# Adjacency-masked graph attention layers followed by a normalised graph convolution

A Trainium2 kernel in raw Bass, and a series of changes to it. Each change is traced through the code, then its result is given.

The loop indices fix the sizes: `CHUNKS` is 8, `PIECES` 4, `TILES` 32, N 4096 and D 256, so one 512-column PSUM bank holds two projected tiles. The vector and scalar engines first normalise `x`, and each attention layer then projects `h`, forms scores chunk by chunk, exponentiates and masks them, and accumulates a residual update per row tile. The last layer's `x1` is normalised again, scaled by the inverse root of the vertex degree, turned, and multiplied by `w_conv` into `wh_hi` and `wh_lo`, after which one of two branches multiplies by the adjacency: `exact` uses a stored bf16 copy and `general` uses the float32 matrix. Each engine runs its own program, PSUM banks and two-slot SBUF buffers are shared under several names, and explicit semaphores with running counts order every hand-over.

## The inputs

The reference program's inputs, by name, type and shape:

~~~text
x: float32 [4096, 256]
adj: float32 [4096, 4096]
L0_gnn_W_stack: float32 [2, 256, 512]
L1_gnn_weight: float32 [256, 256]
~~~

## The kernel

This version passes the check below. Parts that the changes do not touch are left out, as marked.

~~~python
from contextlib import ExitStack
import concourse.bass as bass
from concourse import mybir
def gnn_kernel(nc, x, adj, w_stack, w_conv, out):
    f32 = mybir.dt.float32
    f32r = mybir.dt.float32r
    bf16 = mybir.dt.bfloat16
    ALU = mybir.AluOpType
    ACT = mybir.ActivationFunctionType
    AX = mybir.AxisListType
    ds = bass.ds
    P = 128
    N, D = x.shape
    LAYERS = w_stack.shape[0]
    TILES = N // P
    DH = D // P
    CW = 512
    CHUNKS = N // CW
    TPC = CW // P
    AW = 1024
    PIECES = N // AW
    CPP = AW // CW
    GROUPS = 4
    TPG = TILES // GROUPS
    EPS = 1e-5
    SLOPE = 0.01
    LEAD = 2
    COUNT_OWN_AT = (1, 3)
    COUNT_AT = (5, 7)
    COMPARE_AT = (0, 1, 3, 5)
# ... lines 31 to 33 left out
    with ctx:
        def sem(name):
            return ctx.enter_context(nc.semaphore(name))
        h_dram = nc.dram_tensor("h_dram", ((LAYERS + 1) * N, D), f32).ap()
        x1_dram = nc.dram_tensor("x1_dram", (N, D), f32).ap()
        adj_bf_dram = nc.dram_tensor("adj_bf_dram", (PIECES, N, AW), bf16).ap()
        wht_dram = nc.dram_tensor("wht_dram", (TILES * P, 2 * DH * P), f32).ap()
        def sb(name, shape, dt, scope=ctx):
            return scope.enter_context(nc.sbuf_tensor(name, shape, dt))
# ... lines 43 to 81 left out
        S = sb("S", [P, 2, N], f32, attn_scope)
# ... lines 83 to 97 left out
        adj_t = sb("adj_t", [P, 2, TILES, P], bf16, conv_scope)
        v_raw = sb("v_raw", [P, DH, D], f32, conv_scope)
        v_hi = sb("v_hi", [P, DH, D], f32r, conv_scope)
        v_lo = sb("v_lo", [P, DH, D], f32r, conv_scope)
        gch = sb("gch", [P, 2, TPC, D], f32, conv_scope)
        gt_hi = sb("gt_hi", [P, 2, DH, CW], f32r, conv_scope)
        gt_lo = sb("gt_lo", [P, 2, DH, CW], f32r, conv_scope)
        adj_tile = sb("adj_tile", [P, 2, N], f32, conv_scope)
        conv_y = sb("conv_y", [P, 3, D], f32, conv_scope)
        conv_out = sb("conv_out", [P, 2, D], f32, conv_scope)
        conv_scope.close()
        bank = [ctx.enter_context(nc.psum_tensor(f"bank{b}", [P, CW], f32)) for b in range(8)]
        SCORE_BANKS, TURN_BANKS, ACC_BANKS = bank[0:4], bank[4:6], bank[6:8]
        HT_BANKS, WH_BANKS, WS_BANKS, NAT_BANKS = bank[0:2], bank[2:4], bank[4:6], bank[6:8]
        G_BANKS = bank[2:4], bank[4:6]
        ident_zeroed, ident_ready = sem("ident_zeroed"), sem("ident_ready")
        x_landed = [sem(f"x_landed{g}") for g in range(GROUPS)]
        x1_landed = [sem(f"x1_landed{i}") for i in range(CHUNKS)]
        x1_ready, x1_stored = sem("x1_ready"), [sem(f"x1_stored{p}") for p in range(2)]
        stats_ready, tile_stats_ready = sem("stats_ready"), sem("tile_stats_ready")
# ... lines 118 to 120 left out
        adj_t_landed, adj_t_copied = [sem(f"adj_t_landed{p}") for p in range(2)], sem("adj_t_copied")
        radicand_ready, root_ready, ln_step = sem("radicand_ready"), sem("root_ready"), sem("ln_step")
        ln_coef_ready, h0_ready = sem("ln_coef_ready"), sem("h0_ready")
        w_landed, w_hi_ready, w_lo_ready = sem("w_landed"), sem("w_hi_ready"), sem("w_lo_ready")
        hch_landed = [sem(f"hch_landed{p}") for p in range(2)]
        ht_turned, ht_hi_ready, ht_lo_ready = sem("ht_turned"), sem("ht_hi_ready"), sem("ht_lo_ready")
        proj_made, proj_hi_ready, proj_lo_ready = sem("proj_made"), sem("proj_hi_ready"), sem("proj_lo_ready")
        nat_turned, nat_hi_copied, nat_lo_copied = sem("nat_turned"), sem("nat_hi_copied"), sem("nat_lo_copied")
        wt_stored = [sem(f"wt_stored{p}") for p in range(2)]
        wht_landed = [sem(f"wht_landed{p}") for p in range(2)]
        hres_landed = [sem(f"hres_landed{p}") for p in range(2)]
        adj_landed = [sem(f"adj_landed{q}") for q in range(PIECES)]
        scores_made, scores_copied, neg_max_ready = sem("scores_made"), sem("scores_copied"), sem("neg_max_ready")
        exp_done, masked, deg_counted = sem("exp_done"), sem("masked"), sem("deg_counted")
        turned, pt_hi_ready, pt_lo_ready = sem("turned"), sem("pt_hi_ready"), sem("pt_lo_ready")
        accumulated, acc_free = sem("accumulated"), sem("acc_free")
        row_sum_ready, inv_sum_ready, h_next_ready, tile_finished = sem("row_sum_ready"), sem("inv_sum_ready"), sem("h_next_ready"), sem("tile_finished")
        h_stored = [sem(f"h_stored{p}") for p in range(2)]
        v_landed, v_hi_ready, v_lo_ready = sem("v_landed"), sem("v_hi_ready"), sem("v_lo_ready")
        gch_ready, gt_turned = sem("gch_ready"), sem("gt_turned")
        gt_hi_ready, gt_lo_ready = sem("gt_hi_ready"), sem("gt_lo_ready")
        conv_proj_made, conv_proj_hi, conv_proj_lo = sem("conv_proj_made"), sem("conv_proj_hi"), sem("conv_proj_lo")
        adj_tile_landed = [sem(f"adj_tile_landed{p}") for p in range(2)]
        conv_step, conv_out_ready = sem("conv_step"), sem("conv_out_ready")
        out_stored = [sem(f"out_stored{p}") for p in range(2)]
        CONV = LAYERS * TILES
        H0_STORES = 16 * CHUNKS // 2
        PAIR = 2
        def first(i):
            return isinstance(i, int) and i == 0
        def rows(ap, start, tiles):
            return ap[ds(start, tiles * P), :].rearrange("(t p) d -> p t d", p=P)
        def three_passes(pe, acc, stationary, moving, start, stop):
            (s_hi, s_lo), (m_hi, m_lo) = stationary, moving
            pe.matmul(acc, s_hi, m_hi, start=start, stop=False)
            pe.matmul(acc, s_hi, m_lo, start=False, stop=False)
            return pe.matmul(acc, s_lo, m_hi, start=False, stop=stop)
        def by_adjacency(engine, exact, general):
            engine.wait_ge(flag_ready, 1)
            changed = engine.value_load(inexact_flag[0:1, 0:1], min_val=0, max_val=AW)
            with engine.If(changed == 1):
                exact()
            with engine.Else():
                general()
        block = ctx.enter_context(nc.Block())
        @block.sync
        def _(sp):
            for g in range(GROUPS):
                sp.dma_start(x_all[:, g * TPG:(g + 1) * TPG, :],
                             rows(x, g * TPG * P, TPG)).then_inc(x_landed[g], 16)
            with sp.Fori(0, LAYERS) as l:
                def load_chunk(i, par, i2=None):
                    if i2 is not None:
                        sp.wait_ge(h_stored[par], l * (16 * TILES // 2) + i2 * 16 + 16)
                    sp.dma_start(hch[:, par], rows(h_dram, l * N + i * CW, TPC)
                                 ).then_inc(hch_landed[par], 16)
                for p in range(2):
                    sp.wait_ge(h_stored[p], l * (H0_STORES - 16 + 16 * TILES // 2) + 16)
                    sp.wait_ge(x1_stored[p], l * (16 * TILES // 2) + 16)
                sp.dma_start(w_raw[:], w_rows[ds(l * D, D), :].rearrange("(k p) n -> p k n", p=P)
                             ).then_inc(w_landed, 16)
                def load_adj(t, q):
                    sp.dma_start(adj_ring[:, q, :], adj[ds(t * P, P), q * AW:(q + 1) * AW]
                                 ).then_inc(adj_landed[q], 16)
                def load_wht(t, par):
                    sp.dma_start(wht[:, par].rearrange("p a b n -> p (a b n)").bitcast(f32),
                                 wht_dram[ds(t * P, P), :]).then_inc(wht_landed[par], 16)
                def load_hres(t, par):
                    sp.dma_start(h_res[:, par, :], h_dram[ds(l * N + t * P, P), :]
                                 ).then_inc(hres_landed[par], 16)
                    sp.dma_start(x_in[:, par, :], x[ds(t * P, P), :]).then_inc(hres_landed[par], 16)
                def store_bf(t, q):
                    sp.wait_ge(deg_counted, (l * TILES + t) * CHUNKS + (q + 1) * CPP)
                    sp.dma_start(adj_bf_dram[q, ds(t * P, P), :], adj_bf[:, q % 2, :]
                                 ).then_inc(bf_stored[q % 2], 16)
# ... lines 196 to 207 left out
                for q in range(PIECES):
                    load_adj(0, q)
                def proj_step(i, par, i2, more):
                    store_wt(i, par)
                    if more:
                        sp.wait_ge(ht_turned, (l * CHUNKS + i) * DH + DH)
                        load_chunk(i + 2, par, i2 + 1)
                with sp.Fori(0, CHUNKS // 2 - 1) as i2:
                    for par in range(2):
                        proj_step(i2 * 2 + par, par, i2, True)
                for par in range(2):
                    proj_step(CHUNKS - PAIR + par, par, None, False)
                for p in range(2):
                    sp.wait_ge(wt_stored[p], (l + 1) * (16 * 2 * DH * CHUNKS // 2))
# ... lines 222 to 249 left out
            for p in range(2):
                sp.wait_ge(x1_stored[p], LAYERS * (16 * TILES // 2) + 16 - 16 * TPC // 2)
            def load_x1(i):
                sp.dma_start(x1[:, i * TPC:(i + 1) * TPC, :], rows(x1_dram, i * CW, TPC)
                             ).then_inc(x1_landed[i], 16)
            load_x1(0)
            sp.dma_start(v_raw[:], w_conv.rearrange("(k p) n -> p k n", p=P)).then_inc(v_landed, 16)
            for i in range(1, CHUNKS - 1):
                load_x1(i)
            def load_turned(t, par, q):
                sp.dma_start_transpose(adj_t[:, par, q * AW // P:(q + 1) * AW // P, :],
                                       adj_bf_dram[q, ds(t * P, P), :]).then_inc(adj_t_landed[par], 16)
# ... lines 262 to 272 left out
            def conv_exact():
                with sp.Fori(0, TILES // 2 - 1) as t2:
                    for par in range(2):
                        for q in range(PIECES):
                            sp.wait_ge(adj_t_copied, (t2 * 2 + par) * PIECES + q + 1)
                            load_turned(t2 * 2 + par + PAIR, par, q)
            def conv_general():
                for par in range(2):
                    sp.dma_start(adj_tile[:, par, :], adj[par * P:(par + 1) * P, :]
                                 ).then_inc(adj_tile_landed[par], 16)
                with sp.Fori(0, TILES // 2 - 1) as t2:
                    for par in range(2):
                        sp.wait_ge(turned, (CONV + t2 * 2 + par) * CHUNKS + CHUNKS)
                        sp.dma_start(adj_tile[:, par, :], adj[ds((t2 * 2 + par + PAIR) * P, P), :]
                                     ).then_inc(adj_tile_landed[par], 16)
# ... lines 288 to 312 left out
        def _(act):
            for g in range(GROUPS):
                grp = slice(g * TPG, (g + 1) * TPG)
                act.wait_ge(radicand_ready, g + 1)
                act.activation(root[:, 0, grp], radicand[:, 0, grp], ACT.Sqrt).then_inc(root_ready, 1)
                act.wait_ge(ln_coef_ready, g + 1)
                for par in range(2):
                    chunk = g * 2 + par
                    with act.Fori(chunk * TPC, (chunk + 1) * TPC) as t:
                        act.activation(x_all[:, ds(t, 1), :], x_all[:, ds(t, 1), :], ACT.Relu,
                                       bias=ln_bias[:, ds(t, 1)], scale=ln_scale[:, ds(t, 1)]
                                       ).then_inc(h0_ready, 1)
                    act.wait_ge(h0_ready, (chunk + 1) * TPC)
                    if g > 0:
                        act.wait_ge(h_stored[par], g * 16)
                    act.dma_start(rows(h_dram, chunk * CW, TPC), x_all[:, chunk * TPC:(chunk + 1) * TPC, :]
                                  ).then_inc(h_stored[par], 16)
            def turned_hi(n, par):
                act.wait_ge(turned, n + 1)
                act.copy(pt_hi[:, par, :], TURN_BANKS[par][:, :]).then_inc(pt_hi_ready, 1)
            with act.Fori(0, LAYERS) as l:
                act.wait_ge(w_landed, (l + 1) * 16)
                act.copy(w_hi[:], w_raw[:]).then_inc(w_hi_ready, 1)
                def ht_hi_part(i, par):
                    for half in range(DH):
                        act.wait_ge(ht_turned, (l * CHUNKS + i) * DH + half + 1)
                        act.copy(ht_hi[:, par, half, :], HT_BANKS[half][:, :]).then_inc(ht_hi_ready, 1)
                def proj_hi_part(i, par, i2, m):
                    act.wait_ge(proj_made, (l * CHUNKS + i) * 4 + m + 1)
                    if m < DH:
                        if m == 0 and not first(i2):
                            act.wait_ge(wt_stored[par], (l * (CHUNKS // 2) + i2) * (16 * 2 * DH))
                        act.copy(wt_hi[:, par, m, :], WH_BANKS[m][:, :]).then_inc(proj_hi_ready, 1)
                    else:
                        act.copy(ws_hi[:, m - DH, ds(i * CW, CW)], WS_BANKS[m - DH][:, :]
                                 ).then_inc(proj_hi_ready, 1)
                def proj_step(i, par, i2, more):
                    for m in range(3):
                        proj_hi_part(i, par, i2, m)
# ... lines 352 to 365 left out
                for par in range(2):
                    proj_step(CHUNKS - PAIR + par, par, CHUNKS // 2 - 1, par == 0)
                def exp_chunk(t, par, c):
                    g = l * TILES + t
                    if c == 0:
                        act.wait_ge(neg_max_ready, g + 1)
                    s = S[:, par, c * CW:(c + 1) * CW]
                    act.activation(s, s, ACT.Exp, bias=neg_max[:, par:par + 1],
                                   accum_out=exp_sum[:, par, c:c + 1]).then_inc(exp_done, 1)
                def count_degree(t, q):
                    g = l * TILES + t
                    act.wait_ge(adj_landed[q], (g + 1) * 16)
                    if not (first(t) and q < 2):
                        act.wait_ge(compared, g * CHUNKS + (q - 1) * CPP)
                        act.wait_ge(bf_stored[q % 2], g * (16 * PIECES // 2) + (q // 2) * 16)
# ... lines 381 to 383 left out
                def store_h(t, par):
                    act.wait_ge(h_next_ready, l * TILES + t + 1)
                    act.dma_start(h_dram[ds((l + 1) * N + t * P, P), :], h_next[:, par, :]
                                  ).then_inc(h_stored[par], 16)
                    act.wait_ge(x1_ready, l * TILES + t + 1)
                    act.dma_start(x1_dram[ds(t * P, P), :], x1_out[:, par, :]).then_inc(x1_stored[par], 16)
                def step(t, par, more, before):
                    n = (l * TILES + t) * CHUNKS
                    for c in range(CHUNKS):
                        if c < CHUNKS - 1:
                            turned_hi(n + c + 1, (c + 1) % 2)
                        elif more:
                            turned_hi(n + CHUNKS, 0)
                        if c < 4:
                            exp_chunk(t, par, c + 4)
                        if more and c >= 6:
                            exp_chunk(t + 1, 1 - par, 2 * (c - 6))
                            exp_chunk(t + 1, 1 - par, 2 * (c - 6) + 1)
                        if more and c in COUNT_AT:
                            count_degree(t + 1, COUNT_AT.index(c))
                        if c in COUNT_OWN_AT:
                            count_degree(t, 2 + COUNT_OWN_AT.index(c))
                        if c == 2 and before:
                            store_h(t - 1, 1 - par)
                act.wait_ge(scores_made, l * (TILES * CHUNKS) + 1)
                for q in range(2):
                    count_degree(0, q)
                for c in range(4):
                    exp_chunk(0, 0, c)
                turned_hi(l * TILES * CHUNKS, 0)
                for par in range(2):
                    step(par, par, True, par == 1)
                with act.Fori(1, TILES // 2 - 1) as t2:
                    for par in range(2):
                        step(t2 * 2 + par, par, True, True)
                for par in range(2):
                    step(TILES - PAIR + par, par, par == 0, True)
                act.wait_ge(compared, (l + 1) * (TILES * CHUNKS))
                for p in range(2):
                    act.wait_ge(bf_stored[p], (l + 1) * (16 * TILES * PIECES // 2))
                act.wait_ge(x1_ready, (l + 1) * TILES)
                store_h(TILES - 1, 1)
            def normalise(i, par):
                for j in range(TPC):
                    act.activation(gch[:, par, j, :], x1[:, ds(i * TPC + j, 1), :], ACT.Relu,
                                   bias=ln_bias[:, ds(i * TPC + j, 1)],
                                   scale=ln_scale[:, ds(i * TPC + j, 1)]).then_inc(gch_ready, 1)
            act.wait_ge(radicand_ready, GROUPS + 1)
            act.activation(root[:], radicand[:], ACT.Sqrt).then_inc(root_ready, 1)
            act.wait_ge(ln_coef_ready, GROUPS + 1)
            for i in range(CHUNKS):
                act.wait_ge(x1_landed[i], 16)
                if i < PAIR:
                    normalise(i, i)
            act.wait_ge(v_landed, 16)
            act.copy(v_hi[:], v_raw[:]).then_inc(v_hi_ready, 1)
            def gt_hi_part(i, par):
                for half in range(DH):
                    act.wait_ge(gt_turned, i * DH + half + 1)
                    act.copy(gt_hi[:, par, half, :], HT_BANKS[half][:, :]).then_inc(gt_hi_ready, 1)
            def conv_proj_step(i, par, more):
                if more >= 1:
                    gt_hi_part(i + 1, 1 - par)
                if more == 2:
                    normalise(i + 2, par)
                for b in range(2):
                    act.wait_ge(conv_proj_made, i * 2 + b + 1)
                    act.copy(wh_hi[:, ds(i * TPC + 2 * b, 2), :],
                             G_BANKS[par][b][:, :].rearrange("p (t d) -> p t d", d=D)).then_inc(conv_proj_hi, 1)
            gt_hi_part(0, 0)
            with act.Fori(0, CHUNKS // 2 - 1) as i2:
                for par in range(2):
                    conv_proj_step(i2 * 2 + par, par, 2)
            for par in range(2):
                conv_proj_step(CHUNKS - PAIR + par, par, 1 - par)
            def store_out(t, par):
                act.wait_ge(conv_out_ready, t + 1)
                act.dma_start(out[ds(t * P, P), :], conv_out[:, par, :]).then_inc(out_stored[par], 16)
            def copy_turned(t, par, t2, q):
                if q == 0:
                    act.wait_ge(adj_t_landed[par], (t2 + 1) * (16 * PIECES))
                act.wait_ge(accumulated, CONV * CHUNKS + (t * PIECES + q - 1) * CPP)
                act.copy(pt[:, q % 2].rearrange("p a (j n) -> p (a j) n", n=P),
                         adj_t[:, par, q * AW // P:(q + 1) * AW // P, :]).then_inc(adj_t_copied, 1)
            def exact_step(t, par, t2, more, before):
                for q in range(PIECES):
                    copy_turned(t, par, t2, q)
                    if q == 2 and before:
                        store_out(t - 1, 1 - par)
            def general_step(t, par, t2, more, before):
                for c in range(CHUNKS):
                    if c < CHUNKS - 1 or more:
                        turned_hi((CONV + t) * CHUNKS + c + 1, (c + 1) % 2)
                    if c == 3 and before:
                        store_out(t - 1, 1 - par)
            def over_tiles(step):
                for par in range(2):
                    step(par, par, 0, True, par == 1)
                with act.Fori(1, TILES // 2 - 1) as t2:
                    for par in range(2):
                        step(t2 * 2 + par, par, t2, True, True)
                for par in range(2):
                    step(TILES - PAIR + par, par, TILES // 2 - 1, par == 0, True)
                store_out(TILES - 1, 1)
            def conv_general():
                turned_hi(CONV * CHUNKS, 0)
                over_tiles(general_step)
            by_adjacency(act, lambda: over_tiles(exact_step), conv_general)
        @block.vector
        def _(dve):
            done = [0]
            def ln_link(ins):
                done[0] += 1
                ins.then_inc(ln_step, 1)
                dve.wait_ge(ln_step, done[0])
            def coefficients(n, tiles, conv):
                mean_e, mean_o, sq_e, sq_o = (stats[:, tiles, s] for s in (1, 4, 2, 5))
                var = variance[:, tiles]
                ln_link(dve.tensor_tensor(mean2[:, tiles], mean_e, mean_o, ALU.add))
                ln_link(dve.tensor_tensor(var, mean_e, mean_o, ALU.subtract))
                ln_link(dve.scalar_tensor_tensor(var, var, D / 4, var, ALU.mult, ALU.mult))
                ln_link(dve.tensor_tensor(var, var, sq_e, ALU.add))
                ln_link(dve.tensor_tensor(var, var, sq_o, ALU.add))
                kinds = slice(0, 2) if conv else slice(0, 1)
                if conv:
                    degree = radicand[:, 1, tiles]
                    ln_link(dve.tensor_reduce(degree, deg_part[:, tiles, :], AX.X, ALU.add))
                    ln_link(dve.tensor_scalar(degree, degree, 1.0, None, ALU.add))
                dve.tensor_scalar(radicand[:, 0, tiles], var, 1.0 / D, EPS, ALU.mult, ALU.add).then_inc(radicand_ready, 1)
                dve.wait_ge(radicand_ready, n)
                dve.wait_ge(root_ready, n)
                r, a, f = inv_root[:, kinds, tiles], radicand[:, kinds, tiles], root[:, kinds, tiles]
                ln_link(dve.reciprocal(r, f))
                ln_link(dve.scalar_tensor_tensor(f, r, -0.5, r, ALU.mult, ALU.mult))
                ln_link(dve.tensor_tensor(f, f, a, ALU.mult))
                ln_link(dve.scalar_tensor_tensor(r, f, 1.5, r, ALU.add, ALU.mult))
                if conv:
                    ln_link(dve.tensor_tensor(ln_scale[:, tiles], inv_root[:, 0, tiles], inv_root[:, 1, tiles],
                                              ALU.mult))
                else:
                    ln_link(dve.tensor_copy(ln_scale[:, tiles], inv_root[:, 0, tiles]))
                dve.scalar_tensor_tensor(ln_bias[:, tiles], mean2[:, tiles], -0.5, ln_scale[:, tiles], ALU.mult,
                                         ALU.mult).then_inc(ln_coef_ready, 1)
            for g in range(GROUPS):
                dve.wait_ge(x_landed[g], 16)
                with dve.Fori(g * TPG, (g + 1) * TPG) as t:
                    dve.bn_stats(stats[:, ds(t, 1), :], x_all[:, ds(t, 1), :]).then_inc(stats_ready, 1)
                dve.wait_ge(stats_ready, (g + 1) * TPG)
                coefficients(g + 1, slice(g * TPG, (g + 1) * TPG), False)
            dve.memset(inexact[:, 0:PIECES], 0.0).then_inc(acc_free, 2)
# ... lines 534 to 536 left out
            def turned_lo(n, par):
                dve.wait_ge(turned, n + 1)
                dve.wait_ge(pt_hi_ready, n + 1)
                dve.tensor_tensor(pt_lo[:, par, :], TURN_BANKS[par][:, :], pt_hi[:, par, :].bitcast(f32),
                                  ALU.subtract).then_inc(pt_lo_ready, 1)
            with dve.Fori(0, LAYERS) as l:
# ... lines 543 to 545 left out
                def ht_lo_part(i, par):
                    for half in range(DH):
                        dve.wait_ge(ht_hi_ready, (l * CHUNKS + i) * DH + half + 1)
                        dve.tensor_tensor(ht_lo[:, par, half, :], HT_BANKS[half][:, :],
                                          ht_hi[:, par, half, :].bitcast(f32), ALU.subtract
                                          ).then_inc(ht_lo_ready, 1)
                def proj_lo_part(i, par, m):
                    dve.wait_ge(proj_hi_ready, (l * CHUNKS + i) * 4 + m + 1)
                    if m < DH:
                        dst, src, hi = wt_lo[:, par, m, :], WH_BANKS[m], wt_hi[:, par, m, :]
                    else:
                        dst, src, hi = (ws_lo[:, m - DH, ds(i * CW, CW)], WS_BANKS[m - DH],
                                        ws_hi[:, m - DH, ds(i * CW, CW)])
                    dve.tensor_tensor(dst, src[:, :], hi.bitcast(f32), ALU.subtract).then_inc(proj_lo_ready, 1)
# ... lines 560 to 576 left out
                def copy_scores(t, par, c):
# ... lines 578 to 582 left out
                    if c == CHUNKS - 1:
                        dve.wait_ge(scores_copied, n + 1)
                        dve.tensor_reduce(neg_max[:, par:par + 1], chunk_max[:, par, :], AX.X, ALU.max,
                                          negate=True).then_inc(neg_max_ready, 1)
                def sum_rows(t, par):
                    g = l * TILES + t
                    dve.wait_ge(exp_done, (g + 1) * CHUNKS)
                    dve.tensor_reduce(row_sum[:, par:par + 1], exp_sum[:, par, :], AX.X, ALU.add
                                      ).then_inc(row_sum_ready, 1)
                    dve.wait_ge(row_sum_ready, g + 1)
                    dve.reciprocal(inv_sum[:, par:par + 1], row_sum[:, par:par + 1]).then_inc(inv_sum_ready, 1)
                def finish_tile(t, par, t2):
                    g = l * TILES + t
                    dve.wait_ge(accumulated, (g + 1) * CHUNKS)
                    dve.wait_ge(inv_sum_ready, g + 1)
                    dve.wait_ge(hres_landed[par], (l * (TILES // 2) + t2 + 1) * 32)
                    dve.scalar_tensor_tensor(y_sum[:], ACC_BANKS[par][:, 0:D], inv_sum[:, par:par + 1],
                                             h_res[:, par, :], ALU.mult, ALU.add).then_inc(acc_free, 1)
                    dve.wait_ge(acc_free, g + 3)
                    dve.wait_ge(h_stored[par], (l * (TILES // 2) + t2) * 16 + H0_STORES)
                    dve.scalar_tensor_tensor(h_next[:, par, :], y_sum[:], SLOPE, y_sum[:], ALU.mult,
                                             ALU.max).then_inc(h_next_ready, 1)
                    dve.wait_ge(h_next_ready, g + 1)
                    if not first(t2):
                        dve.wait_ge(x1_stored[par], (l * (TILES // 2) + t2) * 16 + 16)
                    dve.tensor_tensor(x1_out[:, par, :], x_in[:, par, :], h_next[:, par, :], ALU.add
                                      ).then_inc(x1_ready, 1)
                    dve.wait_ge(x1_ready, g + 1)
                    dve.bn_stats(stats[:, ds(t, 1), :], x1_out[:, par:par + 1, :]).then_inc(tile_finished, 1)
                def compare(t, q):
                    n = (l * TILES + t) * CHUNKS + (q + 1) * CPP
                    dve.wait_ge(deg_counted, n)
                    dve.wait_ge(masked, n)
                    piece = adj_ring[:, q, :]
                    dve.scalar_tensor_tensor(piece, piece, 1.0, adj_bf[:, q % 2, :], ALU.mult, ALU.not_equal,
                                             accum_out=inexact[:, ds(t * PIECES + q, 1)]
                                             ).then_inc(compared, CPP)
                def step(t, par, t2, more, before):
                    n = (l * TILES + t) * CHUNKS
                    for c in range(CHUNKS):
                        if more >= 1 and c < last_step_c:
                            copy_scores(t + 1, 1 - par, c + LEAD)
                        if more == 2 and c >= last_step_c:
                            copy_scores(t + 2, par, c - last_step_c)
                        if c < CHUNKS - 1 or more:
                            turned_lo(n + c + 1, (c + 1) % 2)
                        if c == 0 and before:
                            finish_tile(t - 1, 1 - par, t2 if par else t2 - 1)
                        if c == 4:
                            sum_rows(t, par)
                        if c in COMPARE_AT:
                            compare(t, COMPARE_AT.index(c))
                for c in range(CHUNKS):
                    copy_scores(0, 0, c)
                for c in range(LEAD):
                    copy_scores(1, 1, c)
                turned_lo(l * TILES * CHUNKS, 0)
                for t in range(2 * PAIR):
                    step(t, t % 2, t // 2, 2, t > 0)
                with dve.Fori(2, TILES // 2 - 1) as t2:
                    for par in range(2):
                        step(t2 * 2 + par, par, t2, 2, True)
                for par in range(2):
                    step(TILES - PAIR + par, par, TILES // 2 - 1, 1 - par, True)
                finish_tile(TILES - 1, 1, TILES // 2 - 1)
            dve.wait_ge(tile_finished, LAYERS * TILES + 1)
            coefficients(GROUPS + 1, slice(0, TILES), True)
            dve.wait_ge(v_hi_ready, 1)
            dve.tensor_tensor(v_lo[:], v_raw[:], v_hi[:].bitcast(f32), ALU.subtract).then_inc(v_lo_ready, 1)
            dve.wait_ge(compared, LAYERS * TILES * CHUNKS)
            dve.tensor_reduce(inexact_row[:], inexact[:], AX.X, ALU.max).then_inc(inexact_row_ready, 1)
            dve.wait_ge(inexact_most_ready, 1)
            dve.tensor_copy(inexact_flag[:], inexact_most[:]).then_inc(flag_ready, 1)
            def gt_lo_part(i, par):
                for half in range(DH):
                    dve.wait_ge(gt_hi_ready, i * DH + half + 1)
                    dve.tensor_tensor(gt_lo[:, par, half, :], HT_BANKS[half][:, :],
                                      gt_hi[:, par, half, :].bitcast(f32), ALU.subtract
                                      ).then_inc(gt_lo_ready, 1)
            def conv_proj_step(i, par, more):
                if more:
                    gt_lo_part(i + 1, 1 - par)
                for b in range(2):
                    dve.wait_ge(conv_proj_hi, i * 2 + b + 1)
                    dve.tensor_tensor(wh_lo[:, ds(i * TPC + 2 * b, 2), :],
                                      G_BANKS[par][b][:, :].rearrange("p (t d) -> p t d", d=D),
                                      wh_hi[:, ds(i * TPC + 2 * b, 2), :].bitcast(f32),
                                      ALU.subtract).then_inc(conv_proj_lo, 1)
            gt_lo_part(0, 0)
            with dve.Fori(0, CHUNKS // 2 - 1) as i2:
                for par in range(2):
                    conv_proj_step(i2 * 2 + par, par, True)
            for par in range(2):
                conv_proj_step(CHUNKS - PAIR + par, par, par == 0)
            def finish_out(t, par, t2):
                dve.wait_ge(accumulated, (CONV + t + 1) * CHUNKS)
# ... lines 679 to 691 left out
            def exact_step(t, par, t2, more, before):
                if before:
                    finish_out(t - 1, 1 - par, t2 if par else t2 - 1)
            def general_step(t, par, t2, more, before):
                for c in range(CHUNKS):
                    if c < CHUNKS - 1 or more:
                        turned_lo((CONV + t) * CHUNKS + c + 1, (c + 1) % 2)
                    if c == 1 and before:
                        finish_out(t - 1, 1 - par, t2 if par else t2 - 1)
            def over_tiles(step):
                for t in range(2 * PAIR):
                    step(t, t % 2, t // 2, True, t > 0)
                with dve.Fori(2, TILES // 2 - 1) as t2:
                    for par in range(2):
                        step(t2 * 2 + par, par, t2, True, True)
                for par in range(2):
                    step(TILES - PAIR + par, par, TILES // 2 - 1, par == 0, True)
                finish_out(TILES - 1, 1, TILES // 2 - 1)
            def conv_general():
                turned_lo(CONV * CHUNKS, 0)
                over_tiles(general_step)
            by_adjacency(dve, lambda: over_tiles(exact_step), conv_general)
        @block.tensor
        def _(pe):
            def turn(par, c, src):
                b = c % 2
                for j in range(TPC):
                    ins = pe.transpose(TURN_BANKS[b][:, j * P:(j + 1) * P],
                                       src[:, par, c * CW + j * P:c * CW + (j + 1) * P], ident[:])
                ins.then_inc(turned, 1)
# ... lines 722 to 734 left out
            with pe.Fori(0, LAYERS) as l:
                def turn_h(i, par, i2):
                    pe.wait_ge(hch_landed[par], (l * (CHUNKS // 2) + i2 + 1) * 16)
                    if not first(i):
                        pe.wait_ge(ht_lo_ready, (l * CHUNKS + i) * DH)
# ... lines 740 to 760 left out
                def proj_step(i, par, i2, more):
                    G = l * CHUNKS + i
# ... lines 763 to 786 left out
                for par in range(2):
                    proj_step(CHUNKS - PAIR + par, par, CHUNKS // 2 - 1, par == 0)
                def make_scores(t, par, c, t2, wait=True):
                    n = (l * TILES + t) * CHUNKS + c
                    if wait:
# ... lines 792 to 801 left out
                def step(t, par, t2, more):
                    g = l * TILES + t
                    n = g * CHUNKS
                    for c in range(CHUNKS):
                        if more >= 1 and c < last_step_c:
                            make_scores(t + 1, 1 - par, c + LEAD, t2 + par)
                        if more == 2 and c >= last_step_c:
                            make_scores(t + 2, par, c - last_step_c, t2 + 1)
                        if c < CHUNKS - 1:
                            pe.wait_ge(masked, n + c + 2)
                            turn(par, c + 1, S)
                        elif more:
                            pe.wait_ge(masked, n + CHUNKS + 1)
                            turn(1 - par, 0, S)
                        multiply(n + c, par, c, g)
# ... lines 817 to 831 left out
            def turn_g(i, par):
                pe.wait_ge(gch_ready, (i + 1) * TPC)
                if not first(i):
                    pe.wait_ge(gt_lo_ready, i * DH)
                for half in range(DH):
                    for j in range(TPC):
                        ins = pe.transpose(HT_BANKS[half][:, j * P:(j + 1) * P],
                                           gch[:, par, j, half * P:(half + 1) * P], ident[:])
                    ins.then_inc(gt_turned, 1)
            def conv_proj_step(i, par, more):
                if more:
                    turn_g(i + 1, 1 - par)
                pe.wait_ge(gt_lo_ready, (i + 1) * DH)
                if not (isinstance(i, int) and i < 2):
                    pe.wait_ge(conv_proj_lo, (i - 1) * 2)
                for j in range(TPC):
                    for half in range(DH):
                        col = slice(j * P, (j + 1) * P)
                        ins = three_passes(pe, G_BANKS[par][j // 2][:, (j % 2) * D:(j % 2 + 1) * D],
                                           (gt_hi[:, par, half, col], gt_lo[:, par, half, col]),
                                           (v_hi[:, half, :], v_lo[:, half, :]), half == 0, half == DH - 1)
                    if j % 2:
                        ins.then_inc(conv_proj_made, 1)
            turn_g(0, 0)
            pe.wait_ge(v_lo_ready, 1)
            for par in range(2):
                conv_proj_step(par, par, True)
            with pe.Fori(1, CHUNKS // 2 - 1) as i2:
                for par in range(2):
                    conv_proj_step(i2 * 2 + par, par, True)
            for par in range(2):
                conv_proj_step(CHUNKS - PAIR + par, par, par == 0)
            def multiply_exact(t, par, q):
                if q == 0:
                    pe.wait_ge(acc_free, CONV + t + 1)
                pe.wait_ge(adj_t_copied, t * PIECES + q + 1)
                acc = ACC_BANKS[par][:, 0:D]
                for j in range(AW // P):
                    k = q * (AW // P) + j
                    turned_tile = pt[:, q % 2, j // TPC, (j % TPC) * P:(j % TPC + 1) * P]
                    pe.matmul(acc, turned_tile, wh_hi[:, k, :], start=k == 0, stop=False)
                    ins = pe.matmul(acc, turned_tile, wh_lo[:, k, :], start=False, stop=k == TILES - 1)
                ins.then_inc(accumulated, CPP)
            def exact_step(t, par, t2, more):
                for q in range(PIECES):
                    multiply_exact(t, par, q)
            def general_step(t, par, t2, more):
                n = (CONV + t) * CHUNKS
                for c in range(CHUNKS):
                    if c < CHUNKS - 1:
                        turn(par, c + 1, adj_tile)
                    elif more:
                        pe.wait_ge(adj_tile_landed[1 - par], (t2 + par + 1) * 16)
                        turn(1 - par, 0, adj_tile)
                    multiply(n + c, par, c, CONV + t)
            def over_tiles(step):
                with pe.Fori(0, TILES // 2 - 1) as t2:
                    for par in range(2):
                        step(t2 * 2 + par, par, t2, True)
                for par in range(2):
                    step(TILES - PAIR + par, par, TILES // 2 - 1, par == 0)
            def conv_exact():
                pe.wait_ge(conv_proj_lo, 2 * CHUNKS)
                over_tiles(exact_step)
            def conv_general():
                pe.wait_ge(adj_tile_landed[0], 16)
                pe.wait_ge(conv_proj_lo, 2 * CHUNKS)
                turn(0, 0, adj_tile)
                over_tiles(general_step)
            by_adjacency(pe, conv_exact, conv_general)
_INS = ['x', 'adj', 'L0_gnn_W_stack', 'L1_gnn_weight']
def kernel(**inputs):
    import numpy as _np
    import concourse.bacc as _bacc
    from concourse import mybir as _mybir
    from concourse.bass_utils import run_bass_kernel_spmd as _run
    nc = _bacc.Bacc("TRN2", target_bir_lowering=False, num_devices=1)
    arrays, args = {}, []
    for name in _INS:
        a = _np.ascontiguousarray(inputs[name])
        arrays[f"in_{name}_dram"] = a
        args.append(nc.dram_tensor(f"in_{name}_dram", a.shape, _mybir.dt.from_np(a.dtype), kind="ExternalInput").ap())
    shape = inputs['x'].shape
    out = nc.dram_tensor("out_dram", shape, _mybir.dt.float32, kind="ExternalOutput").ap()
    gnn_kernel(nc, *args, out)
    r = _run(nc, [arrays], core_ids=[0])
    return r.results[0]["out_dram"]
~~~

## The check

Each version is built for the chip and then run in the instruction-level simulator with its race detector on. The run must end, and the outputs must be finite and agree with the reference within bounds. A version can fail by a data race (a PSUM bank conflict among them), a semaphore race, a deadlock, NaN or inf, wrong values, a read of memory that it has not written, or a refusal by the build. The simulator fills memory that was never written with NaN and refuses most reads of bytes that still belong to an earlier tile.

## Change 1, to the kernel above

This one passes the check and is taken as given; some later changes start from it.

~~~diff
--- before.py
+++ after.py
@@ -158,7 +158,7 @@
         def by_adjacency(engine, exact, general):
             engine.wait_ge(flag_ready, 1)
             changed = engine.value_load(inexact_flag[0:1, 0:1], min_val=0, max_val=AW)
-            with engine.If(changed == 1):
+            with engine.If(changed == 0):
                 exact()
             with engine.Else():
                 general()
@@ -423,6 +423,9 @@
                     act.wait_ge(bf_stored[p], (l + 1) * (16 * TILES * PIECES // 2))
                 act.wait_ge(x1_ready, (l + 1) * TILES)
                 store_h(TILES - 1, 1)
+            def conv_root(n, tiles):
+                act.wait_ge(radicand_ready, n)
+                act.activation(root[:, :, tiles], radicand[:, :, tiles], ACT.Sqrt).then_inc(root_ready, 1)
             def normalise(i, par):
                 for j in range(TPC):
                     act.activation(gch[:, par, j, :], x1[:, ds(i * TPC + j, 1), :], ACT.Relu,
@@ -431,10 +434,10 @@
             act.wait_ge(radicand_ready, GROUPS + 1)
             act.activation(root[:], radicand[:], ACT.Sqrt).then_inc(root_ready, 1)
             act.wait_ge(ln_coef_ready, GROUPS + 1)
-            for i in range(CHUNKS):
+            for i in range(CHUNKS - 1):
                 act.wait_ge(x1_landed[i], 16)
-                if i < PAIR:
-                    normalise(i, i)
+                if i == 0:
+                    normalise(0, 0)
             act.wait_ge(v_landed, 16)
             act.copy(v_hi[:], v_raw[:]).then_inc(v_hi_ready, 1)
             def gt_hi_part(i, par):
@@ -442,10 +445,9 @@
                     act.wait_ge(gt_turned, i * DH + half + 1)
                     act.copy(gt_hi[:, par, half, :], HT_BANKS[half][:, :]).then_inc(gt_hi_ready, 1)
             def conv_proj_step(i, par, more):
-                if more >= 1:
+                if more:
+                    normalise(i + 1, 1 - par)
                     gt_hi_part(i + 1, 1 - par)
-                if more == 2:
-                    normalise(i + 2, par)
                 for b in range(2):
                     act.wait_ge(conv_proj_made, i * 2 + b + 1)
                     act.copy(wh_hi[:, ds(i * TPC + 2 * b, 2), :],
@@ -453,9 +455,10 @@
             gt_hi_part(0, 0)
             with act.Fori(0, CHUNKS // 2 - 1) as i2:
                 for par in range(2):
-                    conv_proj_step(i2 * 2 + par, par, 2)
+                    conv_proj_step(i2 * 2 + par, par, True)
+            act.wait_ge(x1_landed[CHUNKS - 1], 16)
             for par in range(2):
-                conv_proj_step(CHUNKS - PAIR + par, par, 1 - par)
+                conv_proj_step(CHUNKS - PAIR + par, par, par == 0)
             def store_out(t, par):
                 act.wait_ge(conv_out_ready, t + 1)
                 act.dma_start(out[ds(t * P, P), :], conv_out[:, par, :]).then_inc(out_stored[par], 16)
@@ -895,8 +898,8 @@
                 over_tiles(exact_step)
             def conv_general():
                 pe.wait_ge(adj_tile_landed[0], 16)
+                turn(0, 0, adj_tile)
                 pe.wait_ge(conv_proj_lo, 2 * CHUNKS)
-                turn(0, 0, adj_tile)
                 over_tiles(general_step)
             by_adjacency(pe, conv_exact, conv_general)
 _INS = ['x', 'adj', 'L0_gnn_W_stack', 'L1_gnn_weight']
~~~

## Change 2, on top of change 1

~~~diff
--- before.py
+++ after.py
@@ -158,7 +158,7 @@
         def by_adjacency(engine, exact, general):
             engine.wait_ge(flag_ready, 1)
             changed = engine.value_load(inexact_flag[0:1, 0:1], min_val=0, max_val=AW)
-            with engine.If(changed == 0):
+            with engine.If(changed == 1):
                 exact()
             with engine.Else():
                 general()
@@ -423,9 +423,6 @@
                     act.wait_ge(bf_stored[p], (l + 1) * (16 * TILES * PIECES // 2))
                 act.wait_ge(x1_ready, (l + 1) * TILES)
                 store_h(TILES - 1, 1)
-            def conv_root(n, tiles):
-                act.wait_ge(radicand_ready, n)
-                act.activation(root[:, :, tiles], radicand[:, :, tiles], ACT.Sqrt).then_inc(root_ready, 1)
             def normalise(i, par):
                 for j in range(TPC):
                     act.activation(gch[:, par, j, :], x1[:, ds(i * TPC + j, 1), :], ACT.Relu,
~~~

The change makes `by_adjacency` take `exact` when the loaded flag equals 1 rather than 0, and removes the uncalled function `conv_root`. Two things are to be checked: whether the branch selected by the value in `inexact_flag` gives right results for that adjacency, and whether the first `turn` in `conv_general` writes `TURN_BANKS[0]` only after the reads of `G_BANKS[1][0]` are over.

`compare` sums `ALU.not_equal` between an adjacency piece and its bf16 form `adj_bf`, so a matrix that bf16 holds exactly, such as a 0/1 one, gives flag 0. `engine.If(changed == 1)` sends 0, and every value but 1, to `general`. That branch loads `adj` itself in float32 and needs no exactness, so its arithmetic suits the value. `conv_root` had no caller.

`TURN_BANKS` and `G_BANKS[1]` are both `bank[4:6]`. In step i = 7 the matmuls for j = 0 and 1 fill bank 4 and raise `conv_proj_made` to 15; ACT then copies that bank into `wh_hi`. For step 7 PE awaited `conv_proj_lo` 12, which covers steps 0 to 5, and `gt_lo_ready` 16, which covers `gt_hi_part` of chunk 7, queued on ACT ahead of step 6's copies. `flag_ready` is signalled before `gt_lo_part(0, 0)`.

Inside `conv_general`, `turn(0, 0, adj_tile)` then follows only the DMA count `adj_tile_landed[0]`; `pe.wait_ge(conv_proj_lo, 2 * CHUNKS)` stands behind it. PE's transpose into bank 4 is unordered against ACT's fifteenth copy, a race.

Verdict: it fails with a data race.

Result: the version failed with a data race.

~~~text
PsumBankConflict: PSUM bank conflict (core 0): PE WRITE(bank4) and the earlier Activation READ(bank4) both use PSUM bank 4, partitions 0-31, and nothing orders them: the earlier instruction is Activation instruction #1647 and engine PE is only synchronized with Activation instructions through #1644. Two engines may not access one 2048-byte PSUM bank within the same 32-partition quadrant at the same time, reads included and whether or not their bytes overlap (here partitions 0-127 on Activation and 0-127 on PE): the bank is one single-ported RAM per partition and the hardware does not arbitrate. On trn2 the NEFF runs to completion and NRT reports TRAINIUM_NC_ERROR_TYPE_PSUM_COLLISION (NRT_EXEC_COMPLETED_WITH_ERR, code 1004), a colliding read can return corrupted data and a colliding Activation or DVE write is mostly dropped; measured for every pairing of a PE write, an Activation read or write and a DVE read or write in one block, clean across quadrants and across banks. Order the two with a semaphore wait, or put them on different banks. (neuron-cc's scheduler fences such pairs, in a pass concourse does not run; Tile serializes the accesses to each PSUM bank.)
[cut]
~~~

## Change 3, on top of change 1

~~~diff
--- before.py
+++ after.py
@@ -143,6 +143,7 @@
         adj_tile_landed = [sem(f"adj_tile_landed{p}") for p in range(2)]
         conv_step, conv_out_ready = sem("conv_step"), sem("conv_out_ready")
         out_stored = [sem(f"out_stored{p}") for p in range(2)]
+        EARLY, LATE = slice(0, TILES - TPC), slice(TILES - TPC, TILES)
         CONV = LAYERS * TILES
         H0_STORES = 16 * CHUNKS // 2
         PAIR = 2
@@ -456,6 +457,8 @@
             with act.Fori(0, CHUNKS // 2 - 1) as i2:
                 for par in range(2):
                     conv_proj_step(i2 * 2 + par, par, True)
+            conv_root(GROUPS + 2, LATE)
+            act.wait_ge(ln_coef_ready, GROUPS + 2)
             act.wait_ge(x1_landed[CHUNKS - 1], 16)
             for par in range(2):
                 conv_proj_step(CHUNKS - PAIR + par, par, par == 0)
@@ -649,7 +652,8 @@
                     step(TILES - PAIR + par, par, TILES // 2 - 1, 1 - par, True)
                 finish_tile(TILES - 1, 1, TILES // 2 - 1)
             dve.wait_ge(tile_finished, LAYERS * TILES + 1)
-            coefficients(GROUPS + 1, slice(0, TILES), True)
+            coefficients(GROUPS + 1, EARLY, True)
+            coefficients(GROUPS + 2, LATE, True)
             dve.wait_ge(v_hi_ready, 1)
             dve.tensor_tensor(v_lo[:], v_raw[:], v_hi[:].bitcast(f32), ALU.subtract).then_inc(v_lo_ready, 1)
             dve.wait_ge(compared, LAYERS * TILES * CHUNKS)
~~~

The change splits the final `coefficients` call into `EARLY` and `LATE` tiles and has ACT call `conv_root` for `LATE` after its projection loop. Two things are to be checked: whether every element of `radicand` that the full-width `Sqrt` reads has been written by then, and whether `root_ready` can reach `GROUPS + 2` without needing `v_lo_ready`, which the vector engine signals only after both calls.

`EARLY` is tiles 0 to 27 and `LATE` is tiles 28 to 31. The four opening `coefficients` calls write `radicand[:, 0, tiles]`; row 1 is written under `conv`, through `degree = radicand[:, 1, tiles]`. The `EARLY` call fills row 1 for tiles 0 to 27, raises `radicand_ready` to 5 and waits for `root_ready` 5. At 5 ACT runs `act.activation(root[:], radicand[:], ACT.Sqrt)` over both rows of all 32 tiles. The `LATE` call's write of `radicand[:, 1, 28:32]` stands behind that `root_ready` wait, so the read meets unwritten memory. The roots of the unwritten entries are not used: `EARLY` uses only its own roots, and `conv_root` rewrites the others.

The second place fails too. The `LATE` call holds DVE at `root_ready` 6, ahead of `v_lo_ready`. The sixth increment is `conv_root`, behind ACT's loop. That loop's step 0 awaits `gt_turned` 3 from `turn_g(1, 1)`, which PE reaches after `pe.wait_ge(v_lo_ready, 1)`. The circle closes, but the full-width `Sqrt` runs before the `LATE` call begins, so the unwritten read comes first.

Verdict: it reads memory that it has not written, or goes out of bounds.

Result: the version read memory that it had not written, or went out of bounds.

~~~text
RuntimeError: Attempt to read data for sbuf tensor radicand (id: 19) accessed memory that's partially uninitialized
~~~

## Change 4, to the kernel above

~~~diff
--- before.py
+++ after.py
@@ -430,13 +430,11 @@
                                    scale=ln_scale[:, ds(i * TPC + j, 1)]).then_inc(gch_ready, 1)
             act.wait_ge(radicand_ready, GROUPS + 1)
             act.activation(root[:], radicand[:], ACT.Sqrt).then_inc(root_ready, 1)
-            act.wait_ge(ln_coef_ready, GROUPS + 1)
-            for i in range(CHUNKS):
-                act.wait_ge(x1_landed[i], 16)
-                if i < PAIR:
-                    normalise(i, i)
             act.wait_ge(v_landed, 16)
             act.copy(v_hi[:], v_raw[:]).then_inc(v_hi_ready, 1)
+            act.wait_ge(ln_coef_ready, GROUPS + 1)
+            act.wait_ge(x1_landed[0], 16)
+            normalise(0, 0)
             def gt_hi_part(i, par):
                 for half in range(DH):
                     act.wait_ge(gt_turned, i * DH + half + 1)
@@ -451,7 +449,14 @@
                     act.copy(wh_hi[:, ds(i * TPC + 2 * b, 2), :],
                              G_BANKS[par][b][:, :].rearrange("p (t d) -> p t d", d=D)).then_inc(conv_proj_hi, 1)
             gt_hi_part(0, 0)
-            with act.Fori(0, CHUNKS // 2 - 1) as i2:
+            act.wait_ge(x1_landed[1], 16)
+            normalise(1, 1)
+            for i in range(PAIR):
+                act.wait_ge(x1_landed[i + 2], 16)
+                conv_proj_step(i, i, 2)
+            for i in range(2 * PAIR, CHUNKS):
+                act.wait_ge(x1_landed[i], 16)
+            with act.Fori(1, CHUNKS // 2 - 1) as i2:
                 for par in range(2):
                     conv_proj_step(i2 * 2 + par, par, 2)
             for par in range(2):
~~~

The change copies `v_hi` before the `ln_coef_ready` wait, peels the first two projection steps out of ACT's loop, and spreads the `x1_landed` waits among the `normalise` calls. Two things are to be checked: whether each `normalise` follows the wait on its own chunk's `x1_landed`, and whether `gch_ready` reaches each count that `turn_g` awaits without ACT first needing a later result from the tensor engine.

`normalise(0, 0)` follows the wait on `x1_landed[0]`, and `normalise(1, 1)` the wait on `x1_landed[1]`. The peeled steps i = 0 and 1 wait on `x1_landed[2]` and `x1_landed[3]` before `conv_proj_step(i, i, 2)`, whose `normalise(i + 2, par)` reads chunk 2 or 3. Waits on indices 4 to 7 precede the loop, whose i = 2 to 5 normalise chunks 4 to 7. Each chunk is read once, after its own load.

Each `normalise` adds 4 to `gch_ready`, and `turn_g` for chunk i awaits 4(i + 1). Chunk 0 needs `ln_coef_ready` and a DMA; the `v_hi` copy comes earlier, behind the `radicand_ready` wait, and itself waits only for `v_landed`, so DVE can reach `v_lo_ready`. Chunk 1 follows `gt_hi_part(0, 0)`, fed by `turn_g(0, 0)`. Chunk k from 2 on follows `gt_hi_part` of chunk k - 1, fed by the turn before the one that needs chunk k. That turn also comes after the slot's last reader, `turn_g` of chunk k - 2; the Trainium skill's page "TensorE: Matmul & The Clock Gate" states that matmuls complete in program order. From chunk 3 on, `normalise` also follows the `wh_hi` copies of step k - 3, whose matmuls PE issues before `turn_g` of chunk k - 1. No wait closes a circle.

Verdict: it passes the check.

Result: the version passed the check.

## Change 5, on top of change 1

This one passes the check and is taken as given; a later change starts from it.

~~~diff
--- before.py
+++ after.py
@@ -423,9 +423,6 @@
                     act.wait_ge(bf_stored[p], (l + 1) * (16 * TILES * PIECES // 2))
                 act.wait_ge(x1_ready, (l + 1) * TILES)
                 store_h(TILES - 1, 1)
-            def conv_root(n, tiles):
-                act.wait_ge(radicand_ready, n)
-                act.activation(root[:, :, tiles], radicand[:, :, tiles], ACT.Sqrt).then_inc(root_ready, 1)
             def normalise(i, par):
                 for j in range(TPC):
                     act.activation(gch[:, par, j, :], x1[:, ds(i * TPC + j, 1), :], ACT.Relu,
~~~

## Change 6, on top of change 4

~~~diff
--- before.py
+++ after.py
@@ -423,18 +423,18 @@
                     act.wait_ge(bf_stored[p], (l + 1) * (16 * TILES * PIECES // 2))
                 act.wait_ge(x1_ready, (l + 1) * TILES)
                 store_h(TILES - 1, 1)
+            act.wait_ge(v_landed, 16)
+            act.copy(v_hi[:], v_raw[:]).then_inc(v_hi_ready, 1)
+            act.wait_ge(radicand_ready, GROUPS + 1)
+            act.activation(root[:], radicand[:], ACT.Sqrt).then_inc(root_ready, 1)
+            act.wait_ge(ln_coef_ready, GROUPS + 1)
             def normalise(i, par):
+                if isinstance(i, int) and i % (TPG // TPC) == 0:
+                    act.wait_ge(x1_landed[i // (TPG // TPC)], 16)
                 for j in range(TPC):
                     act.activation(gch[:, par, j, :], x1[:, ds(i * TPC + j, 1), :], ACT.Relu,
                                    bias=ln_bias[:, ds(i * TPC + j, 1)],
                                    scale=ln_scale[:, ds(i * TPC + j, 1)]).then_inc(gch_ready, 1)
-            act.wait_ge(radicand_ready, GROUPS + 1)
-            act.activation(root[:], radicand[:], ACT.Sqrt).then_inc(root_ready, 1)
-            act.wait_ge(v_landed, 16)
-            act.copy(v_hi[:], v_raw[:]).then_inc(v_hi_ready, 1)
-            act.wait_ge(ln_coef_ready, GROUPS + 1)
-            act.wait_ge(x1_landed[0], 16)
-            normalise(0, 0)
             def gt_hi_part(i, par):
                 for half in range(DH):
                     act.wait_ge(gt_turned, i * DH + half + 1)
~~~

The change moves the `v_hi` copy and the `root` computation ahead of `normalise`, puts an `x1_landed` wait inside `normalise` for some integer chunks, and drops the explicit `normalise(0, 0)` with its wait. Two things are to be checked: whether chunk 0 is written to `gch` and counted in `gch_ready` before `turn_g(0, 0)` needs it, and whether each `normalise` reads only `x1` chunks known to have landed.

After the `ln_coef_ready` wait ACT now defines `normalise` and goes on to `gt_hi_part(0, 0)`, whose first line waits for `gt_turned` 0 * `DH` + 0 + 1 = 1. The first call of `normalise` left in ACT's program is `normalise(1, 1)`, behind `gt_hi_part(0, 0)`.

On PE, `turn_g(0, 0)` begins with `pe.wait_ge(gch_ready, (i + 1) * TPC)`, that is 4. `gch_ready` rises by 4 in each `normalise`, so it is 0 here. PE waits for ACT's `normalise`; ACT waits for `gt_turned` 1, which the same `turn_g(0, 0)` raises after its transposes. DVE stops as well, in `gt_lo_part(0, 0)`, at `gt_hi_ready` 1, which ACT's blocked copy would raise. The circle is closed, and chunk 0 is never put into `gch`.

The landing waits hold for the calls that remain. Chunk 1 follows `x1_landed[1]`, chunks 2 and 3 follow the explicit `x1_landed[i + 2]` waits, and chunks 4 to 7 follow the waits on indices 4 to 7. The added wait inside `normalise` asks `x1_landed[1]` for chunk 2, a count already seen. The kernel stops at `gt_turned` and `gch_ready`.

Verdict: it deadlocks.

Result: the version deadlocked.

~~~text
DeadlockException: Deadlock detected!
simulate(): machine quiescent with 29 timeline(s) still parked — deadlock:
  core 0 I-1895: parked on SemWait { wait: SyncWait { sync_type: semaphore, id: 178, ant_name: Some("gt_turned"), wait_mode: sem_ge_imm, wait_value: Some(1), wait_reg: None }, receive_overhead_ns: 8 }
  core 0 I-1897: parked on DeviceAcquire { device: Engine { engine: Activation, component: WAIT_STAGE }, role: OTHER, parts: DeviceParts { mask: 65535, mode: 0 } }
  core 0 I-1899: parked on DeviceAcquire { device: Engine { engine: Activation, component: WAIT_STAGE }, role: OTHER, parts: DeviceParts { mask: 65535, mode: 0 } }
  core 0 I-1900: parked on DeviceAcquire { device: Engine { engine: Activation, component: WAIT_STAGE }, role: OTHER, parts: DeviceParts { mask: 65535, mode: 0 } }
[cut]
~~~

## Change 7, on top of change 5

~~~diff
--- before.py
+++ after.py
@@ -158,7 +158,7 @@
         def by_adjacency(engine, exact, general):
             engine.wait_ge(flag_ready, 1)
             changed = engine.value_load(inexact_flag[0:1, 0:1], min_val=0, max_val=AW)
-            with engine.If(changed == 0):
+            with engine.If(changed == 1):
                 exact()
             with engine.Else():
                 general()
@@ -895,8 +895,8 @@
                 over_tiles(exact_step)
             def conv_general():
                 pe.wait_ge(adj_tile_landed[0], 16)
+                pe.wait_ge(conv_proj_lo, 2 * CHUNKS)
                 turn(0, 0, adj_tile)
-                pe.wait_ge(conv_proj_lo, 2 * CHUNKS)
                 over_tiles(general_step)
             by_adjacency(pe, conv_exact, conv_general)
 _INS = ['x', 'adj', 'L0_gnn_W_stack', 'L1_gnn_weight']
~~~

The change makes `by_adjacency` take `exact` when the flag equals 1 rather than 0, and puts the `conv_proj_lo` wait back before `turn(0, 0, adj_tile)` in `conv_general`. Two things are to be checked: whether the branch selected by `inexact_flag` gives right results for that adjacency, and whether that `conv_proj_lo` wait covers all reads of the bank shared by `TURN_BANKS[0]` and `G_BANKS[1][0]`.

`compare` accumulates `ALU.not_equal` between each piece and the bf16 `adj_bf`, so entries that bf16 holds exactly, as in a 0/1 matrix, leave the flag at 0. With `changed == 1`, 0 selects `general`, as does every count above 1. That branch loads float32 rows of `adj` into `adj_tile`, and `pt_lo` keeps what `pt_hi` loses, so it needs no exactness. Only 1 selects `exact`, where bf16 has rounded no more than one entry of any row's 1024-column piece; a matrix that bf16 holds exactly does not give 1.

`TURN_BANKS[0]` and `G_BANKS[1][0]` are both bank 4. Each of the eight projection steps has two ACT copies raising `conv_proj_hi` and two DVE subtractions raising `conv_proj_lo`, so each ends at 16. The subtraction for step i, half b waits for `conv_proj_hi` i * 2 + b + 1, up to 16 for the last. The Trainium skill's page "PSUM — Partial Sum Buffer" states that an increment attached to an engine instruction fires on its completion. `conv_proj_lo` at `2 * CHUNKS` = 16 therefore means that all 16 copies and all 16 subtractions have finished, step 7's reads of bank 4 among them. The transpose comes behind that wait.

Verdict: it passes the check.

Result: the version passed the check.
